# A change to a kernel

A Trainium2 kernel in raw Bass. Each change is traced through the code before it is run; then its result is given, and at the end why.

## The inputs

From the reference program:

~~~python
kernel_name = 'mk_conv_seq_d4_conv_nchw384_r2_b30434'
~~~

The reference program's inputs, by name, type and shape:

~~~text
x: float32 [2, 192, 112, 112]
L0_conv_qkv_w: float32 [192, 576]
L0_conv_proj_w: float32 [192, 192]
L0_conv_proj_b: float32 [192]
L0_conv_ln1_g: float32 [192]
L0_conv_ln1_b: float32 [192]
L0_conv_ln2_g: float32 [192]
L0_conv_ln2_b: float32 [192]
L0_conv_fc1_w: float32 [192, 768]
L0_conv_fc1_b: float32 [768]
L0_conv_fc2_w: float32 [768, 192]
L0_conv_fc2_b: float32 [192]
L1_conv_fusion_w: float32 [192, 384]
L1_conv_fusion_b: float32 [192]
L1_conv_ln_w: float32 [192]
L1_conv_ln_b: float32 [192]
L2_conv_dw_w: float32 [192, 1, 7, 7]
L2_conv_dw_b: float32 [192]
L2_conv_ln_w: float32 [192]
L2_conv_ln_b: float32 [192]
L2_conv_w1: float32 [192, 768]
L2_conv_b1: float32 [768]
L2_conv_grn_gamma: float32 [768]
L2_conv_grn_beta: float32 [768]
L2_conv_w2: float32 [768, 192]
L2_conv_b2: float32 [192]
L3_conv_w_lk: float32 [192, 1, 13, 13]
L3_conv_w_b0: float32 [192, 1, 5, 5]
L3_conv_w_b1: float32 [192, 1, 7, 7]
L3_conv_w_b2: float32 [192, 1, 7, 7]
L3_conv_w_b3: float32 [192, 1, 3, 3]
L3_conv_w_b4: float32 [192, 1, 3, 3]
L3_conv_w_b5: float32 [192, 1, 3, 3]
L3_conv_bn_gamma: float32 [7, 192]
L3_conv_bn_beta: float32 [7, 192]
L3_conv_bn_mean: float32 [7, 192]
L3_conv_bn_var: float32 [7, 192]
~~~

## The kernel

This version passes the check below. Parts that the changes do not touch are left out, as marked.

~~~python
import concourse.bass as bass
from concourse import mybir
from contextlib import ExitStack
F32 = mybir.dt.float32
F32R = mybir.dt.float32r
ALU = mybir.AluOpType
ACT = mybir.ActivationFunctionType
AX = mybir.AxisListType
C = 192
KC = 2
CH = C // KC
HID = 4 * C
MC = HID // 128
IMG, BY, BX = 2, 14, 7
HW = 112
PER = BY * BX
NB = IMG * PER
NP = NB // 2
NS = IMG * BY
NH, HD = 8, 24
ROW = HW * 8
# ... lines 22 to 30 left out
class Step:
# ... lines 32 to 35 left out
    def blocks(self):
        return [Step(self.g, 2 * self.j + i, 2 * self.unroll) for i in range(2)]
    def back(self, lag):
        return Step(self.g, self.j - lag, self.unroll)
# ... lines 40 to 49 left out
    def inside(self, count):
        return not self.fixed or 0 <= self.n < count
# ... lines 52 to 55 left out
    def turn(self, ring):
        return self.g * (self.unroll // ring) + self.j // ring
# ... lines 58 to 68 left out
def view(ap, dims, shift=0):
    return bass.AP(ap.tensor, ap.offset + shift, [list(ap.ap[0])] + [list(d) for d in dims])
def at(ap, i):
    return ap[:, bass.ds(i, 1)].rearrange("p o c -> p (o c)")
def as_f32(ap):
    return ap.bitcast(F32)
class Scope:
# ... lines 76 to 81 left out
    def sem(self, name):
        return self.nc.alloc_semaphore(f"{self.tag}_{name}")
    def sems(self, name, n):
        return [self.sem(f"{name}{i}") for i in range(n)]
def prepare(nc, a, d, stack):
# ... lines 87 to 98 left out
    zrow = s.sb("zrow", [CH, KC, HW])
    padded = [[s.sb(f"pad{i}{h}", [CH, KC, GSZ]) for h in range(2)] for i in range(2)]
    loaded, var_ok, inv_ok, zeroed, built, biased, stored, chain, cleared = (
        s.sem(x) for x in ("loaded", "var_ok", "inv_ok", "zeroed", "built", "biased", "stored", "chain", "cleared"))
    nload = len(taps) + 1 + 4
    with nc.Block() as block:
        @block.sync
        def _(sp):
# ... lines 107 to 112 left out
            for img in range(IMG):
                for r in (0, HW + 1):
                    sp.dma_start(d["v"][img, :, r, :].rearrange("(k p) x -> p k x", k=KC), zrow[:, :, :]).then_inc(stored, 16)
            sp.wait_ge(built, 1)
            for i in range(2):
                for h in range(2):
                    sp.dma_start(d["taps"][i, h].rearrange("(k p) g -> p k g", k=KC), padded[i][h][:, :, :]).then_inc(stored, 16)
            sp.wait_ge(biased, 1)
            sp.dma_start(d["bias"].rearrange("(k p) -> p k", k=KC), bias[:, :]).then_inc(stored, 16)
            sp.wait_ge(stored, 16 * (2 * IMG + 4 + 1))
        @block.gpsimd
        def _(pool):
            nc.gpsimd.memset(zrow[:, :, :], 0.0).then_inc(zeroed, 1)
            nc.gpsimd.memset(half[:, :, :], -0.5).then_inc(cleared, 1)
            for i in range(2):
                for h in range(2):
                    nc.gpsimd.memset(padded[i][h][:, :, :], 0.0).then_inc(cleared, 1)
# ... lines 130 to 132 left out
            pool.wait_ge(cleared, 1)
            nc.gpsimd.tensor_tensor(inv[:, :, :], bn[:, 3], half[:, :, :], ALU.pow).then_inc(inv_ok, 1)
        @block.vector
        def _(dve):
            done = [0]
            def then(ins):
                done[0] += 1
                ins.then_inc(chain, 1)
                dve.wait_ge(chain, done[0])
            dve.wait_ge(loaded, 16 * nload)
            dve.wait_ge(inv_ok, 1)
            dve.wait_ge(cleared, 5)
# ... lines 145 to 147 left out
            nc.vector.reduce_sum(bias[:, :], shift[:, :, :], AX.X).then_inc(biased, 1)
# ... lines 149 to 167 left out
            nc.vector.nop().then_inc(built, 1)
# ... lines 169 to 175 left out
def expand(eng, d, n, done):
# ... lines 177 to 179 left out
    src = bass.AP(taps.tensor, taps.offset + (RLO[i] + 7 - r) * GP + 7 + group * XGROUP * GSZ, [[GSZ, XGROUP], [-1, 8], [1, RUN[i]]])
    first = 64 * h + 8 * r
    eng.dma_start(d["wide"][i][group * XGROUP:(group + 1) * XGROUP, first:first + 8, :], src).then_inc(done, 16)
def attention(nc, a, d, X, PS, expanded, stack):
# ... lines 184 to 223 left out
    wloaded, ready, loaded = s.sem("wloaded"), s.sem("ready"), s.sems("loaded", 4)
    names = ("cleared", "bias", "bias_kept", "pbias", "weights", "chain",
# ... lines 226 to 228 left out
    q = {x: s.sem(x) for x in names}
# ... lines 230 to 232 left out
    with nc.Block() as block:
        @block.sync
        def _(sp):
            w = a["L0_conv_qkv_w"]
            sp.wait_ge(q["cleared"], 1)
# ... lines 238 to 245 left out
            def body(t):
# ... lines 247 to 251 left out
                sp.dma_start(x[:, t.buf(XR), :], d["x"][bass.ds(t.n, 1)].rearrange("o p c -> (o p) c")).then_inc(loaded[t.buf(4)], 16)
# ... lines 253 to 257 left out
        def _(pool):
            nc.gpsimd.memset(p[:, :, :], 0.0).then_inc(q["cleared"], 1)
            nc.gpsimd.memset(mhalf[:, :], -0.5).then_inc(ready, 1)
            nc.gpsimd.memset(vbd[:, :, :, :, :, :], 0.0).then_inc(ready, 1)
            pool.wait_ge(q["cleared"], 1)
# ... lines 263 to 265 left out
            nc.gpsimd.memset(ident[:, :], 0.0).then_inc(q["cleared"], 1)
            pool.wait_ge(q["cleared"], 2)
# ... lines 268 to 292 left out
        def _(dve):
            done = [0]
            def then(ins):
                done[0] += 1
                ins.then_inc(q["chain"], 1)
                dve.wait_ge(q["chain"], done[0])
# ... lines 299 to 310 left out
            def body(t):
                b = t
                if b.inside(NB):
                    dve.wait_ge(loaded[b.buf(4)], 16 * (b.turn(4) + 1))
# ... lines 315 to 512 left out
class NormUp:
    BANKS = MC // 2
    PACKED = ((slice(0, 128), slice(0, 128), 0), (slice(0, 64), slice(128, C), 1), (slice(64, 128), slice(128, C), 1))
    def __init__(self, nc, s, X, PS, eps, ring):
# ... lines 517 to 532 left out
        self.q = {x: s.sem(x) for x in ("ready", "loaded", "w1_ready", "shift", "scaled", "high", "stats", "aggr", "var_ok", "rstd",
# ... lines 534 to 576 left out
        dve.wait_ge(q["stats"], reached)
        nc.vector.bn_aggr(out=self.mv[:, b.buf(self.ring), :], in_=self.st[:, b.buf(self.ring), :]).then_inc(q["aggr"], 1)
    def rstd(self, pool, b):
        nc, q = self.nc, self.q
        one = slice(b.buf(self.ring), b.buf(self.ring) + 1)
        pool.wait_ge(q["aggr"], b.n + 1)
        nc.gpsimd.tensor_tensor(self.ve[:, one], self.mv[:, b.buf(self.ring), 1:2], self.small[:, 0:1], ALU.add).then_inc(q["var_ok"], 1)
        pool.wait_ge(q["var_ok"], b.n + 1)
        if b.reached(self.ring):
            pool.wait_ge(q["xn_ready"], b.n - self.ring + 1)
        nc.gpsimd.tensor_tensor(self.rs[:, one], self.ve[:, one], self.small[:, 1:2], ALU.pow).then_inc(q["rstd"], 1)
    def normalize(self, dve, pair):
        nc, q = self.nc, self.q
        if pair.reached(1):
            dve.wait_ge(q["xt"], pair.n)
        for b in pair.blocks():
            dve.wait_ge(q["rstd"], b.n + 1)
            one = b.buf(self.ring)
            nc.vector.tensor_scalar(self.xn[:, b.buf(2), :], at(self.X, b.n), self.mv[:, one, 0:1], self.rs[:, one:one + 1],
                                    ALU.subtract, ALU.mult).then_inc(q["xn_ready"], 1)
    def transpose(self, pe, pair, swapped=False):
        nc, q = self.nc, self.q
        pe.wait_ge(q["xn_ready"], pair.n * 2 + 2)
        if pair.reached(1):
            pe.wait_ge(q["h_ready"], pair.n)
        for i in range(2):
            for at_, rows, lo in ((i * 128, 128, 0), (256 + i * 128, 64, 128)):
                out = self.psT[0:rows, at_:at_ + 128]
                if swapped:
                    out = out.rearrange("p (half line col) -> p line half col", half=2, line=8)
                last = nc.tensor.transpose(out, self.xn[:, i, lo:lo + rows], self.ident[:, :])
        last.then_inc(q["xt"], 1)
    def high(self, act, pair):
        nc, q = self.nc, self.q
        act.wait_ge(q["xt"], pair.n + 1)
        if pair.reached(2):
            act.wait_ge(q["up"], (pair.n - 1) * self.BANKS)
        nc.scalar.activation(self.ha[0][:, pair.buf(2), :], self.psT[:, 0:256], ACT.Identity)
        nc.scalar.activation(self.hb[0:64, pair.buf(2), :], self.psT[0:64, 256:512], ACT.Identity).then_inc(q["h_high"], 1)
    def low(self, dve, pair):
        nc, q = self.nc, self.q
        dve.wait_ge(q["h_high"], pair.n + 1)
        nc.vector.tensor_tensor(self.ha[1][:, pair.buf(2), :], self.psT[:, 0:256], as_f32(self.ha[0][:, pair.buf(2), :]), ALU.subtract)
        nc.vector.tensor_tensor(self.hb[64:128, pair.buf(2), :], self.psT[0:64, 256:512], as_f32(self.hb[0:64, pair.buf(2), :]),
                                ALU.subtract).then_inc(q["h_ready"], 1)
    def up(self, pe, pair):
        nc, q = self.nc, self.q
        pe.wait_ge(q["h_ready"], pair.n + 1)
        hi, lo, rest = self.ha[0][:, pair.buf(2), :], self.ha[1][:, pair.buf(2), :], self.hb[:, pair.buf(2), :]
        terms = ((self.wa[0], hi), (self.wa[1], hi), (self.wa[0], lo), (self.wb[0], rest), (self.wb[1], rest))
        for i in range(self.BANKS):
            if pair.reached(1):
                pe.wait_ge(q["gelu"], (pair.n - 1) * self.BANKS + i + 1)
            for e in range(2):
                m = slice((2 * i + e) * 128, (2 * i + e + 1) * 128)
                for j, (w, h) in enumerate(terms):
                    last = nc.tensor.matmul(self.psU[i][:, e * 256:(e + 1) * 256], w[:, m], h, start=(j == 0), stop=(j == len(terms) - 1))
            last.then_inc(q["up"], 1)
    def gelu(self, act, pair, hid):
        nc, q = self.nc, self.q
        for i in range(self.BANKS):
            act.wait_ge(q["up"], pair.n * self.BANKS + i + 1)
            for e in range(2):
                m = 2 * i + e
                last = nc.scalar.activation(hid[:, m, :], self.psU[i][:, e * 256:(e + 1) * 256], ACT.Gelu, bias=self.b1[:, m:m + 1])
            last.then_inc(q["gelu"], 1)
def mlp(nc, a, d, X, PS, stack):
    s = Scope(nc, "mlp", stack)
    n = NormUp(nc, s, X, PS, 1e-5, BX)
    w2 = s.sb("w2", [128, MC, C])
    b2 = s.sb("b2", [128, C])
    x1 = s.sb("x1", [128, 2, C])
    WIDE = HW + 2
    strips = s.sb("strips", [128, 2 * KC * 8 * WIDE])
    strip = strips[0:CH, :].rearrange("p (t k r x) -> p t k r x", t=2, k=KC, r=8)
    sides = strips[0:CH, :].rearrange("p (r x) -> p r x", x=WIDE)[:, :, 0:WIDE:WIDE - 1]
    u = s.sb("u", [CH, 9, HW])
    carry = s.sb("carry", [CH, KC, HW])
    live = s.sb("live", [CH, NS])
    w1raw = strips[:, 0:2 * HID].rearrange("p (k n) -> p k n", k=2)
# ... lines 657 to 663 stand in the diff
        def _(sp):
            n.load(sp, w1raw, a["L0_conv_fc1_w"], a["L0_conv_fc1_b"], a["L0_conv_ln2_g"], a["L0_conv_ln2_b"])
            sp.dma_start(w2[:, :, :], a["L0_conv_fc2_w"].rearrange("(m p) n -> p m n", m=MC)).then_inc(q["w2loaded"], 16)
            sp.dma_start(b2[:, :], a["L0_conv_fc2_b"].partition_broadcast(128)).then_inc(q["w2loaded"], 16)
            for img in range(IMG):
                with sp.Fori(0, BY // 2) as g:
                    for j in range(2):
# ... lines 671 to 680 stand in the diff
            pool.wait_ge(q["w2loaded"], 32)
            def body(t):
                p = t.back(5)
                if p.inside(NP):
                    for b in p.blocks():
                        reached = at_hand(pool, b.n + 1)
                        pool.wait_ge(q["w2loaded"], 32)
                        pool.wait_ge(q["x1_ready"], reached)
                        nc.gpsimd.tensor_copy(at(X, b.n), x1[:, b.buf(2), :]).then_inc(q["kept"], 1)
                p = t.back(1)
                if p.inside(NP):
                    for b in p.blocks():
                        pool.wait_ge(n.q["xn_ready"], b.n + 1)
                        nc.gpsimd.tensor_tensor(at(X, b.n), at(X, b.n), b2[:, :], ALU.add).then_inc(q["biased"], 1)
                if t.inside(NP):
                    for b in t.blocks():
                        n.rstd(pool, b)
            run_steps(pool, NP, U, HEAD, LAG, body)
        @block.vector
        def _(dve):
            n.weights(dve, w1raw)
            dve.wait_ge(n.q["w1_ready"], 2)
            nc.vector.memset(carry[:, :, :], 0.0).then_inc(q["cleared"], 1)
            nc.vector.memset(live[:, :], 1.0).then_inc(q["cleared"], 1)
# ... lines 705 to 710 stand in the diff
                strip_of = Step(p.g, p.j // BX * 2 + p.j % BX // 6, p.unroll // BX * 2)
                return strip_of, strip_of.n * KC + k, strip[:, strip_of.buf(2), k, :, :]
            def across(p, k):
                if not p.inside(NP) or p.j % BX not in (3, 6):
                    return
# ... lines 716 to 722 stand in the diff
                nc.vector.tensor_copy(u[:, 0, :], carry[:, k, :]).then_inc(q["differ"], 1)
                dve.wait_ge(q["differ"], piece * 2 + 2)
                nc.vector.tensor_tensor(carry[:, k, :], u[:, 8, :], view(live[:, bass.ds(strip_of.n, 1)], [[0, HW]]), ALU.mult).then_inc(q["carried"], 1)
                nc.vector.tensor_tensor(u[:, 0:8, :], u[:, 0:8, :], u[:, 1:9, :], ALU.add).then_inc(q["summed"], 1)
            def along(p, k):
                if not p.inside(NP) or p.j % BX not in (3, 6):
                    return
                strip_of, piece, src = piece_of(p, k)
                upper = view(src[:, 0, 0:1], [[WIDE, 8], [-1, HW + 1]], HW + 1)
                lower = view(src[:, 0, 0:1], [[WIDE, 8], [-1, HW + 1]], HW)
                nc.vector.tensor_tensor(upper, upper, lower, ALU.add).then_inc(q["smooth"], 1)
                dve.wait_ge(q["smooth"], piece + 1)
                nc.vector.tensor_tensor(src[:, :, 1:HW + 1], src[:, :, 1:HW + 1], src[:, :, 2:WIDE], ALU.add).then_inc(q["smoothed"], 1)
                dve.wait_ge(q["smoothed"], piece + 1)
                nc.vector.memset(src[:, :, HW + 1:WIDE], 0.0).then_inc(q["sides"], 1)
                dve.wait_ge(q["sides"], piece + 2)
            def body(t):
                p = t.back(1)
                if p.inside(NP):
                    n.normalize(dve, p)
                if t.inside(NP):
                    for b in t.blocks():
                        n.stats(dve, b)
# ... lines 746 to 764 stand in the diff
            act.wait_ge(n.q["w1_ready"], 2)
            act.wait_ge(q["sides"], 1)
            def body(t):
                p = t.back(2)
                if p.inside(NP):
                    n.high(act, p)
                p = t.back(5)
                if p.inside(NP):
# ... lines 773 to 779 stand in the diff
                            last = nc.scalar.activation(dst, src, ACT.Identity)
                        last.then_inc(q["strip_ready"], 1)
                p = t.back(3)
                if p.inside(NP):
                    if p.reached(2):
                        act.wait_ge(q["down"], p.n * 2 - 2)
                    n.gelu(act, p, hid[:, p.buf(2)])
            run_steps(act, NP, U, HEAD, LAG, body)
        @block.tensor
        def _(pe):
            n.shift_bias(pe, w1raw)
            pe.wait_ge(q["w2loaded"], 32)
            def down(p, i):
                b = p.blocks()[i]
                pe.wait_ge(n.q["gelu"], p.n * n.BANKS + n.BANKS)
                if b.reached(2):
                    pe.wait_ge(q["x1_ready"], b.n - 1)
                for m in range(MC):
                    last = nc.tensor.matmul(psD[i], hid[:, p.buf(2), m, i * 128:(i + 1) * 128], w2[:, m, :], start=(m == 0), stop=(m == MC - 1))
                last.then_inc(q["down"], 1)
            def body(t):
                p = t.back(2)
                if p.inside(NP):
                    n.transpose(pe, p)
                p = t.back(4)
                if p.inside(NP):
                    down(p, 0)
                p = t.back(5)
                if p.inside(NP):
                    pe.wait_ge(q["x1_ready"], p.n * 2 + 2)
                    if p.reached(1):
                        pe.wait_ge(q["strip_ready"], p.n * 2)
                    for i in range(2):
                        for k in range(KC):
                            last = nc.tensor.transpose(psT1[:, (2 * i + k) * 128:(2 * i + k + 1) * 128], x1[:, i, k * CH:(k + 1) * CH], n.ident[:, :])
                    last.then_inc(q["x1t"], 1)
                p = t.back(3)
                if p.inside(NP):
                    n.up(pe, p)
                p = t.back(4)
                if p.inside(NP):
                    down(p, 1)
            run_steps(pe, NP, U, HEAD, LAG, body)
def sobel(nc, a, d, X, PS, stack):
    s = Scope(nc, "sobel", stack)
    wf = s.sb("wf", [CH + 1, 2 * KC, C])
    mean = s.sb("mean", [CH + 1, 2 * KC])
    row = s.sb("row", [128, 2, C])
    xu = s.sb("xu", [CH, KC, 9, HW])
    xv = s.sb("xv", [CH, KC, 10, HW])
    edge = s.sb("edge", [CH + 1, 2, 2 * KC, BX, 128])
    f = s.sb("f", [128, 2, BX, C])
    sq = s.sb("sq", [128, 2, C], mybir.dt.bfloat16)
    ss = s.sb("ss", [128, 2, BX])
    ve = s.sb("ve", [128, BX])
    rs = s.sb("rs", [128, 2, BX])
    mhalf = s.sb("mhalf", [128, BX])
    uloaded, vloaded = s.sems("uloaded", KC), s.sems("vloaded", KC)
    q = {x: s.sem(x) for x in ("wloaded", "ready", "wsum", "wmean", "centred", "ex", "ey", "fused", "squared", "var_ok",
                               "rstd", "normed", "scaled", "affine", "gelu", "added", "stored")}
    U, HEAD, LAG = 2, 6, 4
    SLAG = 5
    READY = 2
    def psF(t, j):
        return PS[:, 4 * t.buf(2) + j // 2, j % 2 * 256:j % 2 * 256 + C]
    def in_blocks(t, e):
        return view(edge[0:CH, t.buf(2), e, 0, 0:1], [[8, 8], [64, 2 * BX], [1, 8]])
    def per_block(i):
        return view(row[:, i, 0:1], [[0, BX], [1, C]])
    def rows8(ap):
        return ap.rearrange("p r (b c) -> p r b c", c=8)
    with nc.Block() as block:
        @block.sync
        def _(sp):
            sp.dma_start(wf[0:CH, :, :], a["L1_conv_fusion_wT"].rearrange("(k p) n -> p k n", p=CH)).then_inc(q["wloaded"], 16)
            sp.dma_start(wf[CH:CH + 1, 0, :], a["L1_conv_fusion_b"].partition_broadcast(1)).then_inc(q["wloaded"], 16)
            for i, name in enumerate(("ln_w", "ln_b")):
                sp.dma_start(row[:, i, :], a["L1_conv_" + name].partition_broadcast(128)).then_inc(q["wloaded"], 16)
            def load(t, img, first):
                for k in range(KC):
                    if t.reached(1):
                        sp.wait_ge(q["ex"], t.n * KC + k - KC + 1)
                    sp.dma_start(xu[:, k, :, :], d["u"][img, k * CH:(k + 1) * CH, bass.ds(first, 9), :]).then_inc(uloaded[k], 16)
                    if t.reached(1):
                        sp.wait_ge(q["ey"], t.n * KC + k - KC + 1)
                    sp.dma_start(xv[:, k, :, :], d["v"][img, k * CH:(k + 1) * CH, bass.ds(first, 10), :]).then_inc(vloaded[k], 16)
            def store(t):
                sp.wait_ge(q["added"], t.n + 1)
                sp.dma_start(d["x2"][bass.ds(t.n * BX, BX)].rearrange("b p c -> p b c"), X[:, bass.ds(t.n * BX, BX), :]).then_inc(q["stored"], 16)
            for img in range(IMG):
                for j in range(SLAG):
                    t = Step(0, img * BY + j, 1)
                    load(t, img, 8 * j)
                    if t.reached(SLAG):
                        store(t.back(SLAG))
                with sp.Fori(SLAG, BY) as g:
                    load(Step(g, img * BY, 1), img, g * 8)
                    store(Step(g, img * BY - SLAG, 1))
            for j in range(NS - SLAG, NS):
                store(Step(0, j, 1))
            sp.wait_ge(q["stored"], 16 * NS)
        @block.gpsimd
        def _(pool):
# ... lines 883 to 886 left out
            def body(t):
                b = t.back(2)
                if b.inside(NS):
                    reached = at_hand(pool, b.n * BX + BX)
# ... lines 891 to 894 left out
                    if b.reached(2):
                        pool.wait_ge(q["normed"], b.n * BX - BX)
                    nc.gpsimd.tensor_tensor(rs[:, b.buf(2), :], ve[:, :], mhalf[:, :], ALU.pow).then_inc(q["rstd"], 1)
            run_steps(pool, NS, U, HEAD, LAG, body)
        @block.vector
        def _(dve):
# ... lines 901 to 912 left out
            def edges(t, k):
                dve.wait_ge(uloaded[k], t.n * 16 + 16)
                if t.reached(2):
                    dve.wait_ge(q["fused"], t.n * BX - BX)
# ... lines 917 to 921 left out
            def body(t):
                if t.inside(NS):
                    edges(t, 0)
                c = t.back(4)
                if c.inside(NS):
                    dve.wait_ge(q["gelu"], c.n + 1)
                    strip = X[:, bass.ds(c.n * BX, BX), :]
                    nc.vector.tensor_tensor(strip, strip, f[:, c.buf(2), :, :], ALU.add).then_inc(q["added"], 1)
                b = t.back(3)
                if b.inside(NS):
                    fb = f[:, b.buf(2), :, :]
                    dve.wait_ge(q["normed"], b.n * BX + BX)
# ... lines 934 to 936 left out
                if t.inside(NS):
                    edges(t, 1)
            run_steps(dve, NS, U, HEAD, LAG, body)
        @block.scalar
        def _(act):
            def squares(c, js):
                for j in js:
                    act.wait_ge(q["fused"], c.n * BX + min(j // 2 * 2 + 2, BX))
                    if c.reached(2) and j == 0:
                        act.wait_ge(q["rstd"], c.n - 1)
                    if c.reached(1) or j > 1:
                        act.wait_ge(q["squared"], c.n * BX + j - 1)
                    nc.scalar.activation(sq[:, (c.j * BX + j) % 2, :], psF(c, j), ACT.Square, scale=float(C) ** -0.5,
                                         accum_out=ss[:, c.buf(2), j:j + 1]).then_inc(q["squared"], 1)
            def body(t):
                a, b, c = t.back(4), t.back(2), t.back(1)
                if a.inside(NS):
# ... lines 954 to 956 left out
                if c.inside(NS):
                    squares(c, range(0, 2))
                if b.inside(NS):
# ... lines 960 to 962 left out
                    for j in range(BX):
                        nc.scalar.activation(f[:, b.buf(2), j, :], psF(b, j), ACT.Identity, scale=rs[:, b.buf(2), j:j + 1]).then_inc(q["normed"], 1)
                if c.inside(NS):
                    squares(c, range(2, BX))
            run_steps(act, NS, U, HEAD, LAG, body)
        @block.tensor
        def _(pe):
# ... lines 970 to 972 left out
            def body(t):
                pe.wait_ge(q["ex"], t.n * KC + KC)
                pe.wait_ge(q["ey"], t.n * KC + KC)
                if t.reached(2):
                    pe.wait_ge(q["normed"], t.n * BX - BX)
                for j in range(BX):
# ... lines 979 to 982 left out
            run_steps(pe, NS, U, HEAD, 0, body)
def depthwise(nc, tag, turn, q, loaded, wide, bias, X, PS, out, expanded, stack):
    s = Scope(nc, tag, stack)
    U, HEAD, R, G = 8, 8, 4, 4
    raw = s.sb("raw", [128, U, RUN[turn]])
    mats = s.sb("mats", [128, R, 2, 24, 16])
    xc = s.sb("xc", [128, R, IMG, BY, BX])
    xs = s.sb("xs", [128, R, IMG * BY, BX])
    brow = s.sb("brow", [128, C])
    res = s.sb("res", [128, 2, G, NB]) if out is not None else None
    first = turn * C
    held = slice(RLO[turn], RLO[turn] + NROWS[turn])
    stored = s.sems("stored", 2) if out is not None else None
    def ps(b):
        return PS[:, b.buf(4), 0:NB].rearrange("p (i y x) -> p i y x", i=IMG, y=BY)
    def toeplitz(b, shifted):
        return view(raw[:, b.buf(U), 0:1], [[GP, NROWS[turn]], [1, 16]], 16 * (1 - shifted))
    with nc.Block() as block:
        @block.sync
        def _(sp):
            sp.dma_start(brow[:, :], bias.partition_broadcast(128)).then_inc(q["bloaded"], 16)
            sp.wait_ge(expanded, 16 * EXPANSIONS)
            def body(t):
# ... lines 1006 to 1009 left out
                src = wide[bass.ds(t.n, 1)].rearrange("o p g -> (o p) g")
# ... lines 1011 to 1013 left out
        def _(pool):
            nc.gpsimd.memset(mats[:, :, :, :, :], 0.0).then_inc(q["cleared"], 1)
            nc.gpsimd.memset(xs[:, :, :, :], 0.0).then_inc(q["ready"], 1)
            pool.wait_ge(q["ready"], turn + 1)
            def body(t):
                b = t.ahead(first)
                reached = at_hand(pool, b.n - R + 1)
                pool.wait_ge(q["ready"], turn + 1)
                if b.reached(R):
                    pool.wait_ge(q["conv"], reached)
                for h in range(2):
                    if h:
                        pool.wait_ge(q["xs_half"], b.n + 1)
                    src = X[64 * h:64 * h + 64, :, bass.ds(t.n, 1)].rearrange("p (y x) o -> p y (x o)", x=BX)
                    dst = xs[64 * h:64 * h + 64, b.buf(R), :, :]
                    last = nc.gpsimd.tensor_copy(dst[:, :, h:h + BX - 1], src[:, :, 1 - h:BX - h])
# ... lines 1030 to 1034 left out
        def _(dve):
            dve.wait_ge(q["cleared"], turn + 1)
            def body(t):
# ... lines 1038 to 1040 left out
                nc.vector.tensor_copy(xc[:, b.buf(R)].rearrange("p i y x -> p (i y x)"), X[:, :, bass.ds(t.n, 1)].rearrange("p b o -> p (b o)"))\
                    .then_inc(q["xc_ready"], 1)
                dve.wait_ge(loaded[b.buf(U)], b.turn(U) * 16 + 16)
# ... lines 1044 to 1046 left out
        def _(act):
            act.wait_ge(q["bloaded"], 16 * (turn + 1))
            act.wait_ge(q["cleared"], turn + 1)
            def body(t):
                if t.inside(C):
# ... lines 1052 to 1054 left out
                    act.wait_ge(loaded[b.buf(U)], b.turn(U) * 16 + 16)
# ... lines 1056 to 1062 left out
                if out is None:
                    dst = X[:, :, bass.ds(c.n, 1)].rearrange("p b o -> p (b o)")
                else:
                    dst = res[:, c.buf(2 * G) // G, c.buf(G), :]
                    if c.reached(2 * G) and c.buf(G) == 0:
                        act.wait_ge(stored[c.buf(2 * G) // G], c.turn(2 * G) * 16)
                nc.scalar.activation(dst, src, ACT.Identity, bias=brow[:, bass.ds(c.n, 1)]).then_inc(q["result"], 1)
                if out is not None and c.buf(G) == G - 1:
                    act.wait_ge(q["result"], b.n + 1)
                    act.dma_start(out[bass.ds(c.n - (G - 1), G)].rearrange("c p b -> p c b"), res[:, c.buf(2 * G) // G]).then_inc(stored[c.buf(2 * G) // G], 16)
            run_steps(act, C, U, HEAD, 2, body)
            if out is not None:
                for j in range(2):
                    act.wait_ge(stored[j], 16 * (C // G // 2))
# ... lines 1077 to 1093 left out
def hidden(nc, a, d, X, PS, ss, stack):
    s = Scope(nc, "hid", stack)
    HR = 3
# ... lines 1097 to 1101 left out
    q = {x: s.sem(x) for x in ("sq_dve", "sq_act", "ss")}
    stored = s.sems("stored", HR)
    U, HEAD, LAG = 6, 8, 5
    BY_ACT = 2
    with nc.Block() as block:
        @block.sync
        def _(sp):
            n.load(sp, w1raw, a["L2_conv_w1"], a["L2_conv_b1"], a["L2_conv_ln_w"], a["L2_conv_ln_b"])
            def body(p):
                sp.wait_ge(n.q["gelu"], p.n * n.BANKS + n.BANKS)
                for i, b in enumerate(p.blocks()):
                    sp.dma_start(d["hid"][bass.ds(b.n, 1)].rearrange("o p m t -> (o p) m t"), hid[:, p.buf(HR), :, i * 128:(i + 1) * 128])\
                        .then_inc(stored[p.buf(HR)], 16)
            run_steps(sp, NP, U, HEAD, 0, body)
            for j in range(HR):
                sp.wait_ge(stored[j], 32 * len(range(j, NP, HR)))
        @block.gpsimd
        def _(pool):
            n.constants(pool)
            def body(t):
                p = t.back(5)
                if p.inside(NP):
# ... lines 1124 to 1126 left out
                if t.inside(NP):
                    for b in t.blocks():
                        n.rstd(pool, b)
            run_steps(pool, NP, U, HEAD, LAG, body)
        @block.vector
        def _(dve):
            n.weights(dve, w1raw)
            def body(t):
                p = t.back(1)
                if p.inside(NP):
                    n.normalize(dve, p)
                if t.inside(NP):
                    for b in t.blocks():
                        n.stats(dve, b)
                p = t.back(2)
                if p.inside(NP):
                    n.low(dve, p)
                p = t.back(4)
                if p.inside(NP):
# ... lines 1146 to 1154 left out
            run_steps(dve, NP, U, HEAD, LAG, body)
        @block.scalar
        def _(act):
            act.wait_ge(n.q["w1_ready"], 2)
            def body(t):
                p = t.back(2)
                if p.inside(NP):
                    n.high(act, p)
                p = t.back(4)
                if p.inside(NP):
# ... lines 1165 to 1174 left out
                if p.inside(NP):
                    if p.reached(HR):
                        act.wait_ge(stored[p.buf(HR)], p.turn(HR) * 32)
# ... lines 1178 to 1180 left out
            run_steps(act, NP, U, HEAD, LAG, body)
        @block.tensor
        def _(pe):
            n.shift_bias(pe, w1raw)
            def body(t):
                p = t.back(2)
                if p.inside(NP):
                    n.transpose(pe, p, swapped=True)
                p = t.back(3)
                if p.inside(NP):
                    n.up(pe, p)
            run_steps(pe, NP, U, HEAD, LAG, body)
def response_norm(nc, a, PS, ss, gain2, cvec, stack):
# ... lines 1194 to 1206 left out
    g = {x: s.sem(x) for x in ("loaded", "ready", "tot", "gx", "sums", "chain", "beta", "const")}
    with nc.Block() as block:
# ... lines 1209 to 1231 left out
        def _(dve):
            done = [0]
            def then(ins):
                done[0] += 1
                ins.then_inc(g["chain"], 1)
                dve.wait_ge(g["chain"], done[0])
# ... lines 1238 to 1251 left out
def project(nc, a, d, X, PS, gain2, cvec, stack):
    s = Scope(nc, "down", stack)
    R = BX
# ... lines 1255 to 1257 left out
    q = {x: s.sem(x) for x in ("resid", "down", "out")}
    with nc.Block() as block:
        @block.sync
        def _(sp):
            def body(b):
                if b.reached(R):
                    sp.wait_ge(q["down"], b.n - R + 1)
                sp.dma_start(hid[:, b.buf(R)], d["hid"][bass.ds(b.n, 1)].rearrange("o p m t -> (o p) m t")).then_inc(hloaded[b.buf(R)], 16)
                if b.reached(R):
                    sp.wait_ge(q["out"], b.n - R + 1)
                sp.dma_start(x2[:, b.buf(R), :], d["x2"][bass.ds(b.n, 1)].rearrange("o p c -> (o p) c")).then_inc(xloaded[b.buf(R)], 16)
            run_steps(sp, NB, R, R, 0, body)
        @block.gpsimd
        def _(pool):
            def body(b):
                pool.wait_ge(xloaded[b.buf(R)], b.turn(R) * 16 + 16)
# ... lines 1274 to 1276 left out
        def _(dve):
            def body(b):
                dve.wait_ge(q["resid"], b.n + 1)
                dve.wait_ge(q["down"], b.n + 1)
# ... lines 1281 to 1283 left out
        def _(pe):
            for img in range(IMG):
                def body(b):
                    b = Step(b.g, b.j + img * PER, R)
                    pe.wait_ge(hloaded[b.buf(R)], b.turn(R) * 16 + 16)
                    if b.reached(R):
                        pe.wait_ge(q["out"], b.n - R + 1)
                    for m in range(MC):
                        last = nc.tensor.matmul(PS[:, b.buf(R), 0:C], hid[:, b.buf(R), m, :], gain2[:, img, m, :], start=(m == 0), stop=(m == MC - 1))
                    last.then_inc(q["down"], 1)
                run_steps(pe, PER, R, R, 0, body)
def build(nc, a, out):
    d = {"x": a["x"]}
    d["u"] = nc.dram_tensor("scratch_u", [IMG, C, HW + 1, HW], F32, kind="Internal").ap()
    d["v"] = nc.dram_tensor("scratch_v", [IMG, C, HW + 2, HW], F32, kind="Internal").ap()
# ... lines 1299 to 1306 left out
    with ExitStack() as whole:
        whole.enter_context(nc.allow_non_contiguous_dma(reason="vectors of 192 to 768 elements, once"))
        X = whole.enter_context(nc.sbuf_tensor("X", [128, NB, C], F32))
# ... lines 1310 to 1321 left out
        convs = ({x: sems.sem(x) for x in ("bloaded", "ready", "cleared", "mats_a", "mats_b", "xc_ready", "xs_half", "xs_ready", "conv", "result")},
# ... lines 1323 to 1325 left out
        with ExitStack() as both:
            gain2 = both.enter_context(nc.sbuf_tensor("gain2", [128, IMG, MC, C], F32))
            cvec = both.enter_context(nc.sbuf_tensor("cvec", [128, C], F32))
            with nc.sbuf_tensor("ss", [128, NP, MC], F32) as ss:
# ... lines 1330 to 1337 left out
def kernel(**inputs):
# ... lines 1339 to 1343 left out
    for name, v in inputs.items():
        v = np.asarray(v)
        if name == "x":
            v = v.reshape(IMG, C, BY, 8, BX, 2, 8).transpose(0, 2, 4, 5, 3, 6, 1).reshape(NB, 128, C)
# ... lines 1348 to 1357 left out
    y = r.results[0]["out"].reshape(C, 8, 16, IMG, BY, BX)
    return np.ascontiguousarray(y.transpose(3, 0, 4, 1, 5, 2)).reshape(IMG, C, HW, HW)
~~~

## The check

Each version is built for the chip and then run in the instruction-level simulator with its race detector on. The run must end, and the outputs must be finite and agree with the reference within bounds. A version can fail by a data race, a semaphore race, a deadlock, NaN or inf, wrong values, a read of memory that it has not written, or a refusal by the build. The simulator fills memory that was never written with NaN and refuses most reads of bytes that still belong to an earlier tile.

## Change 1, to the kernel above

~~~diff
--- before.py
+++ after.py
@@ -657,7 +657,7 @@
     hid = s.sb("hid", [128, 2, MC, 256])
     psT1 = PS[0:CH, 5, :]
     psD = [PS[:, 6 + i, 0:C] for i in range(2)]
-    q = {x: s.sem(x) for x in ("w2loaded", "biased", "down", "x1_ready", "kept", "x1t", "strip_ready", "cleared", "sides", "differ", "carried", "summed", "smooth", "smoothed", "stored")}
+    q = {x: s.sem(x) for x in ("w2loaded", "biased", "down", "x1_ready", "kept", "x1t", "strip_ready", "cleared", "sides", "differ", "carried", "summed", "smooth", "smoothed", "u_stored", "v_stored")}
     U, HEAD, LAG = 14, 14, 7
     with nc.Block() as block:
         @block.sync
@@ -671,10 +671,12 @@
                         for k in range(KC):
                             done = (g * 2 + (j + img * BY)) * KC + k
                             sp.wait_ge(q["summed"], done + 1)
-                            sp.dma_start(d["u"][img, k * CH:(k + 1) * CH, bass.ds(g * 16 + 8 * j, 9), :], u[:, :, :]).then_inc(q["stored"], 16)
+                            sp.dma_start(d["u"][img, k * CH:(k + 1) * CH, bass.ds(g * 16 + 8 * j, 9), :], u[:, :, :]).then_inc(q["u_stored"], 16)
                             sp.wait_ge(q["smoothed"], done + 1)
-                            sp.dma_start(d["v"][img, k * CH:(k + 1) * CH, bass.ds(g * 16 + (8 * j + 1), 8), :], strip[:, j, k, :, 1:HW + 1]).then_inc(q["stored"], 16)
-            sp.wait_ge(q["stored"], 32 * NS * KC)
+                            sp.wait_ge(q["v_stored"], done * 16 + 16)
+                            sp.dma_start(d["v"][img, k * CH:(k + 1) * CH, bass.ds(g * 16 + (8 * j + 1), 8), :], strip[:, j, k, :, 1:HW + 1]).then_inc(q["v_stored"], 16)
+            sp.wait_ge(q["u_stored"], 16 * NS * KC)
+            sp.wait_ge(q["v_stored"], 16 * NS * KC + 16)
         @block.gpsimd
         def _(pool):
             n.constants(pool)
@@ -705,6 +707,7 @@
             dve.wait_ge(q["cleared"], 2)
             nc.vector.memset(live[:, BY - 1:NS:BY], 0.0).then_inc(q["cleared"], 1)
             nc.vector.memset(sides, 0.0).then_inc(q["sides"], 1)
+            nc.vector.nop().then_inc(q["v_stored"], 16)
             dve.wait_ge(q["cleared"], 3)
             dve.wait_ge(q["sides"], 1)
             def piece_of(p, k):
@@ -716,7 +719,7 @@
                 strip_of, piece, src = piece_of(p, k)
                 dve.wait_ge(q["strip_ready"], strip_of.n * BX + BX)
                 if strip_of.reached(1) or k:
-                    dve.wait_ge(q["stored"], piece * 32)
+                    dve.wait_ge(q["u_stored"], piece * 16)
                 nc.vector.tensor_tensor(u[:, 1:9, :], src[:, :, 2:WIDE], src[:, :, 0:HW], ALU.subtract).then_inc(q["differ"], 1)
                 if strip_of.reached(1):
                     dve.wait_ge(q["carried"], piece - 1)
@@ -746,19 +749,22 @@
                 p = t.back(2)
                 if p.inside(NP):
                     n.low(dve, p)
-                for k in range(KC):
-                    along(t.back(6 + k), k)
                 p = t.back(4)
                 if p.inside(NP):
                     if p.reached(1):
                         dve.wait_ge(q["x1t"], p.n)
                         dve.wait_ge(q["kept"], p.n * 2)
-                    for b in p.blocks():
+                for i in range(2):
+                    if p.inside(NP):
+                        b = p.blocks()[i]
                         dve.wait_ge(q["down"], b.n + 1)
                         dve.wait_ge(q["biased"], b.n + 1)
                         nc.vector.tensor_tensor(x1[:, b.buf(2), :], psD[b.buf(2)], at(X, b.n), ALU.add).then_inc(q["x1_ready"], 1)
-                for k in range(KC):
-                    across(t.back(5 + k), k)
+                    if i == 0:
+                        for k in range(KC):
+                            along(t.back(6 + k), k)
+                        for k in range(KC):
+                            across(t.back(5 + k), k)
             run_steps(dve, NP, U, HEAD, LAG, body)
         @block.scalar
         def _(act):
@@ -773,7 +779,7 @@
                     act.wait_ge(q["x1t"], p.n + 1)
                     for i, b in enumerate(p.blocks()):
                         if b.reached(2 * BX) and b.buf(BX) == 0:
-                            act.wait_ge(q["stored"], b.turn(BX) * (KC * 32) - KC * 32)
+                            act.wait_ge(q["v_stored"], b.turn(BX) * (KC * 16) - KC * 16 + 16)
                         for k in range(KC):
                             dst = strip[:, b.buf(2 * BX) // BX, k, :, b.buf(BX) * 16 + 1:b.buf(BX) * 16 + 17].rearrange("p r (w c) -> p w r c", w=2)
                             src = psT1[:, (2 * i + k) * 128:(2 * i + k + 1) * 128].rearrange("p (w r c) -> p w r c", w=2, r=8)
~~~

### Trace

1. The hunks, in order.
   - (a) `q`: "stored" is replaced by "u_stored" and "v_stored".
   - (b) sync: the u store increments u_stored by 16. The v store gets an added wait `v_stored >= done * 16 + 16` and increments v_stored by 16. The final waits are 16·NS·KC and 16·NS·KC + 16.
   - (c) vector: a new `nop().then_inc(q["v_stored"], 16)` follows the `sides` memset.
   - (d) `across`: it waits on u_stored at piece·16 instead of stored at piece·32.
   - (e) vector body: `along` and `across` now run between the two x1 additions (PSUM banks 6 and 7).
   - (f) scalar: the strip reuse wait is now on v_stored.

2. Are all names and totals consistent? The mlp code is printed in full across the body and the diff, and no `q["stored"]` remains in it. NS = 28 and KC = 2 give 56 pieces. u_stored ends at 56·16 = 896 and the wait is 896. v_stored ends at 16 + 896 = 912 and the wait is 896 + 16 = 912. Both totals agree.

3. Can two v stores be in flight under one semaphore? That would make ACT's intermediate wait ambiguous, since the Trainium skill's DMA page warns that two transfers in flight on one semaphore can fill each other's count.
   - done = 0: SP waits for 16, which only the nop can supply, because no v transfer has been issued.
   - done = 1: SP waits for 32, the nop plus the whole of v(0).
   - done = 55: SP waits for 896, the nop plus v(0) to v(54).

   Each v store is issued after its predecessor has fully landed, so `sp.wait_ge(q["v_stored"], done * 16 + 16)` closes this.

4. u_stored has no such wait on SP. Can two u stores overlap? u(n) is issued after `summed >= n + 1`. The DVE reaches that sum only after `u_stored >= n * 16`, for n ≥ 1. So u(n-1) has landed before u(n) is issued, and the count is unambiguous.

   The destination also needs this. u stores nine rows at 8s, so row 8s + 8 is written by strip s and again by strip s + 1. Those are pieces n and n + 2, which the same chain orders.

5. Is the nop's increment legal, and does it claim a completion it should not? A nop's increment does not by itself say that earlier engine work is finished. Here it stands for no data: the memset's completion has its own `sides` increment, and SP's v store also needs `smoothed`.

   The skill's DMA page says a DMA semaphore should be dedicated and be 0 at first DMA use. Here it is 16 at that point, from a vector instruction, and another page says compute semaphores step by 1. No printed line shows a builder refusal of a 16-step on a nop. SP orders the nop's increment before the first transfer, so nothing mixes in time. This stays as a residual risk of refusal or of a semaphore complaint.

6. Overwriting u. `across` writes u[:, 1:9] after u_stored reaches piece·16, so every earlier u store has finished reading u. Piece 1 waits for 16, piece 2 for 32, piece 55 for 880. The first piece skips the wait. The old wait also covered v(piece-1), so the question is whether anything on DVE needed that. `across` and `along` touch the strip of their own piece, and the only new writer of a strip buffer is ACT, treated next.

7. ACT reuse of a strip. There are two strip buffers of 7 blocks each.
   - Block 14 (strip 2): turn(7) = 2, so the wait is 2·32 − 32 + 16 = 48, the nop plus v(0) and v(1), which are both halves of strip 0.
   - Block 21 (strip 3): 96 − 32 + 16 = 80, so four v stores.
   - Strip 27: 864 − 32 + 16 = 848, so 52 stores, up to strip 25.

   The u stores do not read the strip; they read u. Are DVE's strip reads covered too? `differ` reads the strip, and `dve.wait_ge(q["differ"], piece * 2 + 2)` precedes everything later on that engine. The smoothing ends in `smoothed`, which SP awaits before v. The late `sides` memset touches column 113 only, while ACT writes columns 1 to 112. The ordering holds.

8. Reordering on DVE: could a wait in `across` now block something it depends on? Take trip t.
   - DVE does low(t-2), then x1 of block 2(t-4), then `along`/`across`, then x1 of block 2(t-4)+1. `across` for pair t-5 (k = 0) needs strip_ready from ACT's trip t.
   - ACT needs high(t-2) and then x1t of pair t-5.
   - PE in trip t does transpose(t-2), down(t-4, 0), then the x1 transposes of pair t-5. down(t-4, 0) needs x1_ready up to 2(t-4)−1. The transposes need x1_ready at 2(t-5)+2 = 2(t-4), which DVE's trip t-1 supplies, now at the end of that trip.

   Nothing there needs the delayed addition of trip t. That addition needs down(t-4, 1), which follows up(t-3) on PE. up(t-3) needs h_ready of pair t-3 and gelu of pair t-4, both from trip t-1.

9. With numbers: t = 8, pair 3, strip 0. PE's down of pair 4 first half, then x1t for pair 3, wait for x1_ready 8. DVE's trip 7 gave blocks 6 and 7, so the count is 8. ACT then makes strip_ready 7 and 8, and `across` wants 7. DVE goes on to block 9 after PE's down(4, 1), which asks x1_ready for 8, already there.

   At t = 9, `along` of piece 0 comes first, then `across` of piece 1 waits for u_stored 16, from u(0), issued on trip 8's `summed`. SP then takes v(0), u(1), and v(1) after trip 10.

   At t = 11, piece 2 needs u_stored 32, and u(1) waits only for v(0)'s issue and summed 2. At t = 12, ACT's block 14 needs v(1), smoothed in trip 10. At t = 15, block 21 needs v(3), smoothed in trip 13. No cycle appears.

10. x1 and the PSUM banks. `x1t >= p.n` and `kept >= p.n * 2` stand before both additions, so x1's two slots are free of PE and Pool reads of the previous pair. Bank 7 is read later in the trip. PE's next write to it, down(p, 1), waits for x1_ready at b.n − 1, which is that read. Bank 6 has the same guard one block earlier.

    Pool waits for x1_ready of pair t-5 in trip t, which is DVE's trip t-1.

11. Tail trips. NP = 98. For t = 98 to 101 the pair t-4 still exists. For 102 to 104, `p.inside(NP)` is false, yet `along` and `across` stand under `if i == 0` outside that test and still run. Pair 97 (97 % 7 = 6) has `across` at 102 and 103 and `along` at 103 and 104, within LAG = 7. The 56 pieces are complete, so SP's final waits are met.

12. Build limits: one semaphore more, no buffer change and no new operand shape. The total of semaphores lies in left-out lines. The register expression `done * 16 + 16` has the form used elsewhere, as in `t.n * 16 + 16`.

13. Weighing: buffers, counts and order all close. The riskiest new access is ACT's overwrite of a strip after a v-only count, closed by the serial wait on SP and by `smoothed`. What remains is the 16-step nop on a DMA semaphore, a possible refusal that no printed line confirms. The forecast is a pass.

Verdict before the run: it passes the check (chance of passing: 77 in 100).

### Result

The version passed the check.

## Why change 1 passed

A near version failed with a semaphore race:

~~~text
SemaphoreRace: SP (I-4736) increments semaphore 141:mlp_v_stored from 32 to 48 and is not ordered after Activation (I-7398)'s wait for it >= 32, which can be met by SP (I-4714) (incremented it to 32) and also by this update: on hardware the wait may pass after either.
~~~

From that version to this one:

~~~diff
--- before.py
+++ after.py
@@ -674,7 +674,8 @@
                             sp.dma_start(d["u"][img, k * CH:(k + 1) * CH, bass.ds(g * 16 + 8 * j, 9), :], u[:, :, :]).then_inc(q["u_stored"], 16)
                             sp.wait_ge(q["smoothed"], done + 1)
+                            sp.wait_ge(q["v_stored"], done * 16 + 16)
                             sp.dma_start(d["v"][img, k * CH:(k + 1) * CH, bass.ds(g * 16 + (8 * j + 1), 8), :], strip[:, j, k, :, 1:HW + 1]).then_inc(q["v_stored"], 16)
             sp.wait_ge(q["u_stored"], 16 * NS * KC)
-            sp.wait_ge(q["v_stored"], 16 * NS * KC)
+            sp.wait_ge(q["v_stored"], 16 * NS * KC + 16)
         @block.gpsimd
         def _(pool):
@@ -707,4 +708,5 @@
             nc.vector.memset(live[:, BY - 1:NS:BY], 0.0).then_inc(q["cleared"], 1)
             nc.vector.memset(sides, 0.0).then_inc(q["sides"], 1)
+            nc.vector.nop().then_inc(q["v_stored"], 16)
             dve.wait_ge(q["cleared"], 3)
             dve.wait_ge(q["sides"], 1)
@@ -778,5 +780,5 @@
                     for i, b in enumerate(p.blocks()):
                         if b.reached(2 * BX) and b.buf(BX) == 0:
-                            act.wait_ge(q["v_stored"], b.turn(BX) * (KC * 16) - KC * 16)
+                            act.wait_ge(q["v_stored"], b.turn(BX) * (KC * 16) - KC * 16 + 16)
                         for k in range(KC):
                             dst = strip[:, b.buf(2 * BX) // BX, k, :, b.buf(BX) * 16 + 1:b.buf(BX) * 16 + 17].rearrange("p r (w c) -> p w r c", w=2)
~~~

The easiest break was ACT's strip reuse wait, an intermediate value on a semaphore raised by a stream of DMAs. The original kernel kept that stream serial through `dve.wait_ge(q["stored"], piece * 32)`. The change narrows this to `u_stored`, which orders only the u stores.

In the near version block 14's wait is 2·32 − 32 = 32, meant as v(0) plus v(1). v(2) needed only its u store issued and `smoothed` at 3, and neither waits for v(1) to land. The message matches: SP I-4736 (likely v(2)) raises 32 to 48, and Activation I-7398 (likely block 14) may be met by it or by I-4714 (likely v(1)). ACT could then overwrite buffer 0 while v(1) still reads it.

Now `sp.wait_ge(q["v_stored"], done * 16 + 16)` holds v(2) until 48, the nop plus v(0) and v(1), so it cannot help meet ACT's wait for 48. The nop supplies the 16 that v(0) waits for, and ACT's bound moves with it. The SP wait alone, without the offset, is not run.

The rule is in the message and in the Trainium skill's DMA page: two DMAs in flight on one semaphore can fill each other's count.

The trace in hindsight. The forecast was right, and step 3 decided it: it asked whether two v stores can be in flight on one semaphore and closed that with the line the near version lacks. Step 7 correctly tied the counts 48, 80 and 848 to the reused strips. Step 9 gives one bound, 8, for both PE waits: `down(4, 0)` itself waits for 7, as step 8 has it. Step 5's doubt about a nop that adds 16 to a DMA semaphore is settled for the build and the simulator only; nothing ran on a chip. Step 12 left the semaphore total to unprinted lines, and the build accepted it.

To carry over. When a shared DMA semaphore is split, check for each new one that, if another engine waits on an intermediate count, every transfer which that wait does not count is issued only after the counted ones have fully landed or after the wait itself; a wait dropped elsewhere may have been what kept them serial.
